# A change to a kernel

A Trainium2 kernel in Tile for eight cores. Each change is traced through the code before it is run; then its result is given, and at the end why.

## The inputs

From the reference program:

~~~python
kernel_name = 'mk_recurrent_d1_jaxref_r8_dbb3de'
_drawn_inputs = setup_float32
def setup_float32(seed: int=0):
    np.random.seed(seed)
    _w = jnp.asarray
    def _L0_attn_setup():
        import jax, jax.numpy as jnp
        import numpy as np
        D_MODEL, NUM_HEADS, D_HEAD, SEQ, BATCH = (128, 16, 64, 512, 1)
        key = jax.random.key(0)
        ks = jax.random.split(key, 5)
        scale = 1.0 / np.sqrt(D_MODEL)
        x = jax.random.normal(ks[0], (BATCH, SEQ, D_MODEL), dtype=jnp.float32)
        W_K = jax.random.normal(ks[1], (NUM_HEADS, D_HEAD, D_MODEL), dtype=jnp.float32) * scale
        W_Q = jax.random.normal(ks[2], (NUM_HEADS, D_HEAD, D_MODEL), dtype=jnp.float32) * scale
        W_V = jax.random.normal(ks[3], (NUM_HEADS, D_HEAD, D_MODEL), dtype=jnp.float32) * scale
        W_O = jax.random.normal(ks[4], (D_MODEL, NUM_HEADS * D_HEAD), dtype=jnp.float32) * scale
        return {'x': x, 'W_K': W_K, 'W_Q': W_Q, 'W_V': W_V, 'W_O': W_O}
    _L0_attn_in = _L0_attn_setup()
    def _L0_ffn_setup():
        import jax, jax.numpy as jnp
        import numpy as np
        HIDDEN = 128
        INTER = 512
        key = jax.random.key(0)
        k1, k2, k3, k4, k5 = jax.random.split(key, 5)
        hidden_states = jax.random.normal(k1, (4, 256, HIDDEN), dtype=jnp.float32)
        W1 = jax.random.normal(k2, (HIDDEN, INTER), dtype=jnp.float32) * (1.0 / np.sqrt(HIDDEN))
        b1 = jax.random.normal(k3, (INTER,), dtype=jnp.float32) * 0.02
        W2 = jax.random.normal(k4, (INTER, HIDDEN), dtype=jnp.float32) * (1.0 / np.sqrt(INTER))
        b2 = jax.random.normal(k5, (HIDDEN,), dtype=jnp.float32) * 0.02
        return {'hidden_states': hidden_states, 'W1': W1, 'b1': b1, 'W2': W2, 'b2': b2}
    _L0_ffn_in = _L0_ffn_setup()
    _d = {'L0_attn_x': _L0_attn_in['x'], 'L0_attn_W_K': _L0_attn_in['W_K'], 'L0_attn_W_Q': _L0_attn_in['W_Q'], 'L0_attn_W_V': _L0_attn_in['W_V'], 'L0_attn_W_O': _L0_attn_in['W_O'], 'L0_ffn_W1': _L0_ffn_in['W1'], 'L0_ffn_b1': _L0_ffn_in['b1'], 'L0_ffn_W2': _L0_ffn_in['W2'], 'L0_ffn_b2': _L0_ffn_in['b2']}
    _x0 = _d['L0_attn_x']
    _d['L0_attn_x'] = jax.random.normal(jax.random.fold_in(jax.random.key(0), 1), (4, 1024, 128), dtype=_x0.dtype)
    del _x0
    return _d
def setup_float32(seed=0):
    import zlib
    import numpy as np
    out = dict(_drawn_inputs(seed))
    spreads = {}
    factors = {'L0_ffn_b1': 8.0, 'L0_ffn_b2': 8.0}
    for name, (base, spread) in spreads.items():
        noise = np.random.default_rng([zlib.crc32(name.encode()), seed]).standard_normal(out[name].shape)
        drawn = base * np.exp(spread * noise) if base else spread * noise
        out[name] = jnp.asarray(drawn.astype(out[name].dtype))
    for name, factor in factors.items():
        out[name] = (out[name] * factor).astype(out[name].dtype)
    return out
def setup_inputs():
    return {k: jnp.asarray(v).astype(jnp.bfloat16) for k, v in setup_float32(0).items()}
~~~

## The kernel

This version passes the check below.

~~~python
import concourse.bass as bass
from concourse import mybir
from concourse.masks import make_identity
BF = mybir.dt.bfloat16
F32 = mybir.dt.float32
ACTF = mybir.ActivationFunctionType
ALU = mybir.AluOpType
ET = mybir.EngineType
def input_shard_spec():
    return {
        "L0_attn_x": (("core_a", "core_b"), None, None),
        "L0_attn_W_K": ("hbm", None, None),
        "L0_attn_W_Q": ("hbm", None, None),
        "L0_attn_W_V": ("hbm", None, None),
        "L0_attn_W_O": (None, "hbm"),
    }
def kernel(tc, ins, outs):
    nc = tc.nc
    x, out = ins["L0_attn_x"], outs[0]
    psum = bass.MemoryType.PSUM
    with (
        tc.tile_pool(name="const", bufs=1) as cp,
        tc.tile_pool(name="work", bufs=2) as wp,
        tc.tile_pool(name="pt", bufs=8) as ptp,
        tc.tile_pool(name="ps_s", bufs=3, space=psum) as ps_s,
        tc.tile_pool(name="ps_z", bufs=1, space=psum) as ps_z,
        tc.tile_pool(name="ps_m", bufs=1, space=psum) as ps_m,
        tc.manual_schedule(engines={ET.PE, ET.Activation}),
    ):
        xs = cp.tile([128, 8, 128], BF, name="xs")
        xv = x[0].rearrange("(t p) d -> p t d", p=128)
        nc.sync.dma_start(out=xs[:, 0:2], in_=xv[:, 0:2])
        wq = cp.tile([128, 4, 128], BF, name="wq")
        wk = cp.tile([128, 4, 128], BF, name="wk")
        wv = cp.tile([128, 4, 128], BF, name="wv")
        wo = cp.tile([128, 4, 128], BF, name="wo")
        def wview(w):
            return w[:, :, :].rearrange("n h d -> (n h) d").rearrange("(c p) d -> p c d", p=128)
        nc.scalar.dma_start(out=wq[:], in_=wview(ins["L0_attn_W_Q"]))
        nc.sync.dma_start(out=wk[:], in_=wview(ins["L0_attn_W_K"]))
        nc.sync.dma_start(out=xs[:, 2:8], in_=xv[:, 2:8])
        nc.scalar.dma_start(out=wv[:], in_=wview(ins["L0_attn_W_V"]))
        w1 = cp.tile([128, 4, 128], BF, name="w1")
        nc.sync.dma_start(out=w1[:], in_=ins["L0_ffn_W1"][:, :].rearrange("h (c i) -> h c i", c=4))
        w2 = cp.tile([128, 4, 128], BF, name="w2")
        nc.sync.dma_start(out=w2[:], in_=ins["L0_ffn_W2"][:, :].rearrange("(c i) h -> i c h", c=4))
        b1 = cp.tile([128, 4], BF, name="b1")
        b2 = cp.tile([128, 128], BF, name="b2")
        with nc.allow_non_contiguous_dma("small bias loads"):
            nc.sync.dma_start(out=b1[:], in_=ins["L0_ffn_b1"][:].rearrange("(c i) -> i c", c=4))
            nc.sync.dma_start(out=b2[:], in_=ins["L0_ffn_b2"][:].partition_broadcast(128))
        nc.sync.dma_start(out=wo[:], in_=ins["L0_attn_W_O"][:, :].rearrange("d (c f) -> d c f", c=4))
        ident = cp.tile([128, 128], BF, name="ident")
        make_identity(nc, ident[:])
        eps = cp.tile([128, 1], F32, name="eps")
        nc.vector.memset(eps[:], 1e-5)
        va = cp.tile([128, 8, 8, 65], BF, name="va")
        nc.gpsimd.memset(va[:, :, :, 64:65], 1.0)
        mv = cp.tile([128, 8, 2], F32, name="mv")
        std = cp.tile([128, 8], F32, name="std")
        rstd = cp.tile([128, 8], F32, name="rstd")
        xn = cp.tile([128, 8, 128], BF, name="xn")
        xh = cp.tile([128, 8, 128], F32, name="xh")
        def ln(t0, t1):
            for t in range(t0, t1):
                st = wp.tile([128, 6], F32, name="st", bufs=4)
                nc.vector.bn_stats(out=st[:], in_=xs[:, t])
                nc.vector.bn_aggr(out=mv[:, t], in_=st[:])
            nc.scalar.activation(std[:, t0:t1], mv[:, t0:t1, 1], ACTF.Sqrt, bias=eps[:])
            nc.vector.reciprocal(rstd[:, t0:t1], std[:, t0:t1])
            for t in range(t0, t1):
                nc.vector.tensor_scalar(
                    out=xn[:, t], in0=xs[:, t], scalar1=mv[:, t, 0:1], scalar2=rstd[:, t : t + 1],
                    op0=ALU.subtract, op1=ALU.mult,
                )
        ln(0, 2)
        ln(2, 8)
        wqT = cp.tile([128, 512], BF, name="wqT")
        wkT = cp.tile([128, 512], BF, name="wkT")
        wvT = cp.tile([128, 512], BF, name="wvT")
        woT = cp.tile([128, 4, 128], BF, name="woT")
        def wtrans(src, dst, scale=1.0, engine="act"):
            p = ps_s.tile([128, 4, 128], BF, name="wtp", tag="s")
            for c in range(4):
                nc.tensor.transpose(p[:, c], src[:, c], ident[:])
            p2 = p[:].rearrange("p c f -> p (c f)")
            if engine == "act":
                nc.scalar.activation(dst, p2, ACTF.Copy, scale=scale)
            else:
                nc.vector.tensor_scalar(out=dst, in0=p2, scalar1=scale, scalar2=None, op0=ALU.mult)
        xnT = cp.tile([128, 1024], BF, name="xnT")
        kq = cp.tile([128, 4, 2, 1024], BF, name="kq")
        def xtrans(jj):
            p = ps_m.tile([128, 256], BF, name="xtp", tag="m")
            for t in range(2):
                nc.tensor.transpose(p[:, t * 128 : t * 128 + 128], xn[:, 2 * jj + t], ident[:])
            nc.vector.tensor_copy(xnT[:, jj * 256 : jj * 256 + 256], p[:])
        def kqproj(c, jj):
            p = ps_m.tile([128, 2, 256], F32, name="kqp", tag="m")
            cols = slice(jj * 256, jj * 256 + 256)
            nc.tensor.matmul(p[:, 0], wkT[:, c * 128 : c * 128 + 128], xnT[:, cols], start=True, stop=True)
            nc.tensor.matmul(p[:, 1], wqT[:, c * 128 : c * 128 + 128], xnT[:, cols], start=True, stop=True)
            nc.vector.tensor_copy(kq[:, c, :, cols], p[:])
        def vproj(kt):
            p = ps_m.tile([128, 8, 64], F32, name="vp", tag="m")
            nc.tensor.matmul(p[:].rearrange("p h e -> p (h e)"), xnT[:, kt * 128 : kt * 128 + 128], wvT[:], start=True, stop=True)
            nc.vector.tensor_copy(va[:, kt, :, 0:64], p[:])
        hT = cp.tile([128, 4, 1024], BF, name="hT")
        g = cp.tile([128, 8, 128], F32, name="g")
        def ffn_h(jj, cc):
            p = ps_m.tile([128, 2, 256], F32, name="hp", tag="m")
            cols = slice(jj * 256, jj * 256 + 256)
            for k in range(2):
                nc.tensor.matmul(p[:, k], w1[:, 2 * cc + k], xnT[:, cols], start=True, stop=True)
            for k in range(2):
                nc.vector.tensor_scalar(
                    out=hT[:, 2 * cc + k, cols], in0=p[:, k], scalar1=b1[:, 2 * cc + k : 2 * cc + k + 1], scalar2=0.0,
                    op0=ALU.add, op1=ALU.max,
                )
        def ffn_y(jj):
            p = ps_m.tile([128, 2, 128], F32, name="yp", tag="m")
            for t in range(2):
                for k in range(4):
                    o = jj * 256 + t * 128
                    nc.tensor.matmul(p[:, t], hT[:, k, o : o + 128], w2[:, k], start=(k == 0), stop=(k == 3))
            y = wp.tile([128, 2, 128], F32, name="y")
            nc.vector.tensor_tensor(out=y[:], in0=p[:], in1=b2[:].unsqueeze(1).to_broadcast([128, 2, 128]), op=ALU.add)
            th = wp.tile([128, 2, 128], F32, name="th")
            nc.scalar.activation(th[:], y[:], ACTF.Tanh, scale=0.5)
            yt = wp.tile([128, 2, 128], F32, name="yt")
            nc.gpsimd.tensor_tensor(out=yt[:], in0=th[:], in1=y[:], op=ALU.mult)
            nc.gpsimd.tensor_tensor(out=g[:, 2 * jj : 2 * jj + 2], in0=yt[:], in1=y[:], op=ALU.add)
        units = []
        for jj in range(4):
            for c in range(4):
                units.append((jj, c, [2 * jj, 2 * jj + 1], True))
                for k in range(0, 2 * jj, 2):
                    units.append((jj, c, [k, k + 1], False))
        pts = {}
        def scores(u):
            jj, c, kts, diag = units[u]
            p = ps_s.tile([128, 2, 512], F32, name="sp", tag="s")
            for i, kt in enumerate(kts):
                q0 = 128 if (diag and i == 1) else 0
                n = 256 - q0
                for hh in range(2):
                    rows = slice(hh * 64, hh * 64 + 64)
                    nc.tensor.matmul(
                        p[:, hh, i * 256 : i * 256 + n],
                        kq[rows, c, 0, kt * 128 : kt * 128 + 128],
                        kq[rows, c, 1, jj * 256 + q0 : jj * 256 + 256],
                        start=(i == 0), stop=(i == 1), skip_group_check=True,
                    )
            pt = ptp.tile([128, 2, 512], BF, name="pt")
            w = 384 if diag else 512
            nc.scalar.activation(pt[:, :, 0:w], p[:, :, 0:w], ACTF.Exp, scale=0.125)
            if diag:
                v = pt[:].rearrange("p h (s q) -> p h s q", s=2)[:, :, :, 0:128]
                nc.gpsimd.affine_select(
                    out=v, in_=v, pattern=[[0, 2], [0, 2], [1, 128]], compare_op=ALU.is_ge, fill=0.0,
                    base=0, channel_multiplier=-1,
                )
            pts[u] = pt
        zps = {}
        zTs = {}
        rden = cp.tile([128, 64], F32, name="rden")
        def av(u):
            jj, c, kts, diag = units[u]
            first = diag
            last = u + 1 == len(units) or units[u + 1][3]
            if first:
                zps[jj, c] = ps_z.tile([128, 2, 2, 65], F32, name="zp", tag="z")
            z = zps[jj, c]
            pt = pts.pop(u)
            st = first
            for i, kt in enumerate(kts):
                for hh in range(2):
                    for t in range(2):
                        if diag and i == 1:
                            if t == 0:
                                continue
                            lhs = pt[:, hh, 256:384]
                        else:
                            lhs = pt[:, hh, i * 256 + t * 128 : i * 256 + t * 128 + 128]
                        nc.tensor.matmul(
                            z[:, t, hh], lhs, va[:, kt, 2 * c + hh], start=st, stop=last and i == 1,
                            skip_group_check=True,
                        )
                        st = False
            if last:
                zfin(jj, c)
        def zfin(jj, c):
            z = zps.pop((jj, c))
            r = rden[:, (jj * 4 + c) * 4 : (jj * 4 + c) * 4 + 4]
            nc.vector.reciprocal(r.rearrange("p (t h) -> p t h", t=2), z[:, :, :, 64])
            zs = wp.tile([128, 2, 2, 64], BF, name="zs", bufs=5)
            nc.vector.tensor_tensor(
                out=zs[:], in0=z[:, :, :, 0:64],
                in1=r.rearrange("p (t h) -> p t h", t=2).unsqueeze(3).to_broadcast([128, 2, 2, 64]), op=ALU.mult,
            )
            zTs[jj, c] = zs
        zTt = {}
        def ztrans(jj, c):
            zs = zTs.pop((jj, c))
            p = ps_m.tile([128, 256], BF, name="ztp", tag="m")
            for t in range(2):
                nc.tensor.transpose(p[:, t * 128 : t * 128 + 128], zs[:, t].rearrange("p h e -> p (h e)"), ident[:])
            zt = wp.tile([128, 256], BF, name="zt", bufs=8)
            nc.vector.tensor_copy(zt[:], p[:])
            zTt[jj, c] = zt
        def outproj(jj):
            p = ps_m.tile([128, 2, 128], F32, name="op", tag="m")
            for t in range(2):
                for c in range(4):
                    nc.tensor.matmul(p[:, t], zTt[jj, c][:, t * 128 : t * 128 + 128], woT[:, c], start=(c == 0), stop=(c == 3))
            sg = wp.tile([128, 2, 128], F32, name="sg")
            nc.vector.tensor_tensor(out=sg[:], in0=p[:], in1=g[:, 2 * jj : 2 * jj + 2], op=ALU.mult)
            mine = wp.tile([128, 256], BF, name="mine", bufs=4)
            nc.vector.tensor_tensor(
                out=mine[:].rearrange("p (t d) -> p t d", t=2), in0=sg[:], in1=xh[:, 2 * jj : 2 * jj + 2], op=ALU.add
            )
            every = wp.tile([128, 8, 256], BF, name="every", bufs=4)
            with tc.collective(replica_groups=[list(range(8))], shared_outs=[every[:]], sems=1) as cc:
                (recv,) = cc.sems
                inc = cc.remote_dma_broadcast_einops(every[:], mine[:], remote_sem=recv, repeat="R p f -> S p R f")
                cc.wait_inc(recv, inc, acquire=[every[:]])
            ob = wp.tile([128, 4, 256], BF, name="ob", bufs=2)
            ev = every[:].rearrange("p (b h) f -> p b h f", h=2)
            nc.vector.tensor_tensor(out=ob[:], in0=ev[:, :, 0], in1=ev[:, :, 1], op=ALU.add)
            for b in range(4):
                nc.sync.dma_start(
                    out=out[b, jj * 256 : jj * 256 + 256, :].rearrange("(t p) d -> p t d", p=128),
                    in_=ob[:, b].rearrange("p (t d) -> p t d", t=2),
                )
        wtrans(wq, wqT[:])
        wtrans(wk, wkT[:])
        xtrans(0)
        kqproj(0, 0)
        kqproj(1, 0)
        nc.vector.tensor_scalar(out=xh[:], in0=xs[:], scalar1=0.5, scalar2=None, op0=ALU.mult)
        fill = []
        fill.append((0, lambda: wtrans(wv, wvT[:], engine="dve")))
        fill.append((0, lambda: vproj(0)))
        fill.append((0, lambda: vproj(1)))
        fill.append((0, lambda: kqproj(2, 0)))
        fill.append((0, lambda: kqproj(3, 0)))
        need = {}
        def block_fill(jj):
            f = [lambda: xtrans(jj)]
            f += [lambda c=c: kqproj(c, jj) for c in range(4)]
            f += [lambda t=t: vproj(2 * jj + t) for t in range(2)]
            return f
        def ffn_fill(jj):
            return [lambda: ffn_h(jj, 0), lambda: ffn_h(jj, 1), lambda: ffn_y(jj)]
        queues = {
            0: [f for _, f in fill] + block_fill(1) + [lambda: wtrans(wo, woT[:].rearrange("p c f -> p (c f)"), scale=0.5, engine="dve")],
            1: ffn_fill(0) + block_fill(2) + ffn_fill(1),
            2: block_fill(3) + ffn_fill(2) + ffn_fill(3),
            3: [],
        }
        n = len(units)
        first_of = {jj: min(u for u in range(n) if units[u][0] == jj) for jj in range(4)}
        nvis = n // 2
        vis_block = [units[2 * v][0] for v in range(nvis)]
        pend_z = []
        for v in range(nvis + 1):
            if v < nvis:
                scores(2 * v)
                scores(2 * v + 1)
                jj = vis_block[v]
                left = sum(1 for w in range(v, nvis) if vis_block[w] == jj)
                q = queues[jj]
                k = -(-len(q) // left)
                todo, queues[jj] = q[:k], q[k:]
            else:
                todo = []
            head = todo[: (3 if v == 0 else 0)]
            for f in head:
                f()
            todo = todo[len(head):]
            zdone = []
            if v > 0:
                for u in (2 * v - 2, 2 * v - 1):
                    av(u)
                    if u + 1 == n or units[u + 1][3]:
                        zdone.append(units[u][:2])
            for f in todo:
                f()
            for jc in pend_z:
                ztrans(*jc)
                if jc[1] == 3:
                    outproj(jc[0])
            pend_z = zdone
        for jc in pend_z:
            ztrans(*jc)
            if jc[1] == 3:
                outproj(jc[0])
~~~

## The check

Each version is built for the chip and then run in the instruction-level simulator with its race detector on. The run must end, and the outputs must be finite and agree with the reference within bounds. A version can fail by a data race, a semaphore race, a deadlock, NaN or inf, wrong values, a read of memory that it has not written, or a refusal by the build. The simulator fills memory that was never written with NaN and refuses most reads of bytes that still belong to an earlier tile. Tile gives a tile its slot at its first write; tiles of one tag take their slots in the order in which the code first writes them, while other ready work may be reordered; a deadlock over slots is found when the kernel is built.

## Change 1, to the kernel above

~~~diff
--- before.py
+++ after.py
@@ -25,111 +25,126 @@
         tc.tile_pool(name="ps_s", bufs=3, space=psum) as ps_s,
         tc.tile_pool(name="ps_z", bufs=1, space=psum) as ps_z,
         tc.tile_pool(name="ps_m", bufs=1, space=psum) as ps_m,
-        tc.manual_schedule(engines={ET.PE, ET.Activation}),
+        tc.manual_schedule(engines={ET.PE, ET.Activation, ET.DVE}),
     ):
-        xs = cp.tile([128, 8, 128], BF, name="xs")
-        xv = x[0].rearrange("(t p) d -> p t d", p=128)
-        nc.sync.dma_start(out=xs[:, 0:2], in_=xv[:, 0:2])
+        xs = cp.tile([128, 4, 2, 128], BF, name="xs")
+        xv = x[0].rearrange("(j p t) d -> p j t d", p=128, t=2)
+        nc.sync.dma_start(out=xs[:, 0], in_=xv[:, 0])
         wq = cp.tile([128, 4, 128], BF, name="wq")
         wk = cp.tile([128, 4, 128], BF, name="wk")
         wv = cp.tile([128, 4, 128], BF, name="wv")
         wo = cp.tile([128, 4, 128], BF, name="wo")
         def wview(w):
-            return w[:, :, :].rearrange("n h d -> (n h) d").rearrange("(c p) d -> p c d", p=128)
-        nc.scalar.dma_start(out=wq[:], in_=wview(ins["L0_attn_W_Q"]))
-        nc.sync.dma_start(out=wk[:], in_=wview(ins["L0_attn_W_K"]))
-        nc.sync.dma_start(out=xs[:, 2:8], in_=xv[:, 2:8])
-        nc.scalar.dma_start(out=wv[:], in_=wview(ins["L0_attn_W_V"]))
+            return w[:, :, :].rearrange("n h d -> (n h) d").rearrange("(p c) d -> p c d", p=128)
+        nc.gpsimd.dma_start(out=wk[:], in_=wview(ins["L0_attn_W_K"]))
+        nc.sync.dma_start(out=wq[:], in_=wview(ins["L0_attn_W_Q"]))
+        for j in range(1, 4):
+            nc.sync.dma_start(out=xs[:, j], in_=xv[:, j])
+        nc.sync.dma_start(out=wv[:], in_=wview(ins["L0_attn_W_V"]))
         w1 = cp.tile([128, 4, 128], BF, name="w1")
         nc.sync.dma_start(out=w1[:], in_=ins["L0_ffn_W1"][:, :].rearrange("h (c i) -> h c i", c=4))
-        w2 = cp.tile([128, 4, 128], BF, name="w2")
-        nc.sync.dma_start(out=w2[:], in_=ins["L0_ffn_W2"][:, :].rearrange("(c i) h -> i c h", c=4))
         b1 = cp.tile([128, 4], BF, name="b1")
         b2 = cp.tile([128, 128], BF, name="b2")
         with nc.allow_non_contiguous_dma("small bias loads"):
             nc.sync.dma_start(out=b1[:], in_=ins["L0_ffn_b1"][:].rearrange("(c i) -> i c", c=4))
             nc.sync.dma_start(out=b2[:], in_=ins["L0_ffn_b2"][:].partition_broadcast(128))
+        w2 = cp.tile([128, 4, 128], BF, name="w2")
+        nc.sync.dma_start(out=w2[:], in_=ins["L0_ffn_W2"][:, :].rearrange("(c i) h -> i c h", c=4))
         nc.sync.dma_start(out=wo[:], in_=ins["L0_attn_W_O"][:, :].rearrange("d (c f) -> d c f", c=4))
+        eps = cp.tile([128, 1], F32, name="eps")
+        nc.vector.memset(eps[:], 1e-5)
         ident = cp.tile([128, 128], BF, name="ident")
         make_identity(nc, ident[:])
-        eps = cp.tile([128, 1], F32, name="eps")
-        nc.vector.memset(eps[:], 1e-5)
         va = cp.tile([128, 8, 8, 65], BF, name="va")
         nc.gpsimd.memset(va[:, :, :, 64:65], 1.0)
-        mv = cp.tile([128, 8, 2], F32, name="mv")
-        std = cp.tile([128, 8], F32, name="std")
-        rstd = cp.tile([128, 8], F32, name="rstd")
-        xn = cp.tile([128, 8, 128], BF, name="xn")
-        xh = cp.tile([128, 8, 128], F32, name="xh")
-        def ln(t0, t1):
-            for t in range(t0, t1):
-                st = wp.tile([128, 6], F32, name="st", bufs=4)
-                nc.vector.bn_stats(out=st[:], in_=xs[:, t])
-                nc.vector.bn_aggr(out=mv[:, t], in_=st[:])
-            nc.scalar.activation(std[:, t0:t1], mv[:, t0:t1, 1], ACTF.Sqrt, bias=eps[:])
-            nc.vector.reciprocal(rstd[:, t0:t1], std[:, t0:t1])
-            for t in range(t0, t1):
-                nc.vector.tensor_scalar(
-                    out=xn[:, t], in0=xs[:, t], scalar1=mv[:, t, 0:1], scalar2=rstd[:, t : t + 1],
+        mv = cp.tile([128, 4, 2, 2], F32, name="mv")
+        std = cp.tile([128, 4, 2], F32, name="std")
+        rstd = cp.tile([128, 4, 2], F32, name="rstd")
+        xn = cp.tile([128, 4, 2, 128], BF, name="xn")
+        xh = cp.tile([128, 4, 2, 128], F32, name="xh")
+        def ln_stat(j):
+            sts = []
+            for t in range(2):
+                st = wp.tile([128, 6], F32, name="st", bufs=8)
+                nc.vector.bn_stats(out=st[:], in_=xs[:, j, t])
+                sts.append(st)
+            for t in range(2):
+                nc.vector.bn_aggr(out=mv[:, j, t], in_=sts[t][:])
+        def ln_std(a, b):
+            nc.scalar.activation(std[:, a:b], mv[:, a:b, :, 1], ACTF.Sqrt, bias=eps[:])
+        def ln_rstd(a, b):
+            nc.vector.reciprocal(rstd[:, a:b], std[:, a:b])
+        def ln_norm(j, eng):
+            for t in range(2):
+                eng.tensor_scalar(
+                    out=xn[:, j, t], in0=xs[:, j, t], scalar1=mv[:, j, t, 0:1], scalar2=rstd[:, j, t : t + 1],
                     op0=ALU.subtract, op1=ALU.mult,
                 )
-        ln(0, 2)
-        ln(2, 8)
         wqT = cp.tile([128, 512], BF, name="wqT")
         wkT = cp.tile([128, 512], BF, name="wkT")
         wvT = cp.tile([128, 512], BF, name="wvT")
         woT = cp.tile([128, 4, 128], BF, name="woT")
-        def wtrans(src, dst, scale=1.0, engine="act"):
+        def wtrans(src, dst, scale=1.0, engine="act", il=True):
             p = ps_s.tile([128, 4, 128], BF, name="wtp", tag="s")
             for c in range(4):
                 nc.tensor.transpose(p[:, c], src[:, c], ident[:])
-            p2 = p[:].rearrange("p c f -> p (c f)")
+            d = dst.rearrange("d (p c) -> d c p", c=4) if il else dst.rearrange("d (c p) -> d c p", c=4)
             if engine == "act":
-                nc.scalar.activation(dst, p2, ACTF.Copy, scale=scale)
+                nc.scalar.activation(d, p[:], ACTF.Copy, scale=scale)
             else:
-                nc.vector.tensor_scalar(out=dst, in0=p2, scalar1=scale, scalar2=None, op0=ALU.mult)
+                nc.vector.tensor_scalar(out=d, in0=p[:], scalar1=scale, scalar2=None, op0=ALU.mult)
         xnT = cp.tile([128, 1024], BF, name="xnT")
         kq = cp.tile([128, 4, 2, 1024], BF, name="kq")
+        def evict(engine, dst, src):
+            if engine == "act":
+                nc.scalar.copy(dst, src)
+            else:
+                nc.vector.tensor_copy(dst, src)
         def xtrans(jj):
-            p = ps_m.tile([128, 256], BF, name="xtp", tag="m")
-            for t in range(2):
-                nc.tensor.transpose(p[:, t * 128 : t * 128 + 128], xn[:, 2 * jj + t], ident[:])
-            nc.vector.tensor_copy(xnT[:, jj * 256 : jj * 256 + 256], p[:])
-        def kqproj(c, jj):
-            p = ps_m.tile([128, 2, 256], F32, name="kqp", tag="m")
+            p = ps_m.tile([128, 2, 128], BF, name="xtp", tag="m")
+            for t in range(2):
+                nc.tensor.transpose(p[:, t], xn[:, jj, t], ident[:])
+            nc.vector.tensor_copy(
+                xnT[:, jj * 256 : jj * 256 + 256].rearrange("d (p t) -> d t p", t=2), p[:]
+            )
+        def kqproj(cs, jj, engine="dve"):
+            p = ps_s.tile([128, len(cs), 2, 256], F32, name="kqp", tag="s")
             cols = slice(jj * 256, jj * 256 + 256)
-            nc.tensor.matmul(p[:, 0], wkT[:, c * 128 : c * 128 + 128], xnT[:, cols], start=True, stop=True)
-            nc.tensor.matmul(p[:, 1], wqT[:, c * 128 : c * 128 + 128], xnT[:, cols], start=True, stop=True)
-            nc.vector.tensor_copy(kq[:, c, :, cols], p[:])
-        def vproj(kt):
-            p = ps_m.tile([128, 8, 64], F32, name="vp", tag="m")
-            nc.tensor.matmul(p[:].rearrange("p h e -> p (h e)"), xnT[:, kt * 128 : kt * 128 + 128], wvT[:], start=True, stop=True)
-            nc.vector.tensor_copy(va[:, kt, :, 0:64], p[:])
+            for i, c in enumerate(cs):
+                for k, w in enumerate((wkT, wqT)):
+                    nc.tensor.matmul(p[:, i, k], w[:, c * 128 : c * 128 + 128], xnT[:, cols], start=True, stop=True)
+            evict(engine, kq[:, cs[0] : cs[-1] + 1, :, cols], p[:])
+        def vproj(jj, engine="dve"):
+            p = ps_s.tile([128, 2, 8, 64], F32, name="vp", tag="s")
+            for t in range(2):
+                kt = 2 * jj + t
+                nc.tensor.matmul(p[:, t].rearrange("p h e -> p (h e)"), xnT[:, kt * 128 : kt * 128 + 128], wvT[:], start=True, stop=True)
+            evict(engine, va[:, 2 * jj : 2 * jj + 2, :, 0:64], p[:])
         hT = cp.tile([128, 4, 1024], BF, name="hT")
-        g = cp.tile([128, 8, 128], F32, name="g")
-        def ffn_h(jj, cc):
-            p = ps_m.tile([128, 2, 256], F32, name="hp", tag="m")
+        g = cp.tile([128, 4, 2, 128], F32, name="g")
+        def ffn_h(jj):
+            p = ps_s.tile([128, 4, 256], F32, name="hp", tag="s")
             cols = slice(jj * 256, jj * 256 + 256)
-            for k in range(2):
-                nc.tensor.matmul(p[:, k], w1[:, 2 * cc + k], xnT[:, cols], start=True, stop=True)
-            for k in range(2):
+            for k in range(4):
+                nc.tensor.matmul(p[:, k], w1[:, k], xnT[:, cols], start=True, stop=True)
+            for k in range(4):
                 nc.vector.tensor_scalar(
-                    out=hT[:, 2 * cc + k, cols], in0=p[:, k], scalar1=b1[:, 2 * cc + k : 2 * cc + k + 1], scalar2=0.0,
+                    out=hT[:, k, cols], in0=p[:, k], scalar1=b1[:, k : k + 1], scalar2=0.0,
                     op0=ALU.add, op1=ALU.max,
                 )
         def ffn_y(jj):
             p = ps_m.tile([128, 2, 128], F32, name="yp", tag="m")
             for t in range(2):
                 for k in range(4):
-                    o = jj * 256 + t * 128
-                    nc.tensor.matmul(p[:, t], hT[:, k, o : o + 128], w2[:, k], start=(k == 0), stop=(k == 3))
+                    hv = hT[:, k, jj * 256 : jj * 256 + 256].rearrange("i (p t) -> i t p", t=2)
+                    nc.tensor.matmul(p[:, t], hv[:, t], w2[:, k], start=(k == 0), stop=(k == 3))
             y = wp.tile([128, 2, 128], F32, name="y")
             nc.vector.tensor_tensor(out=y[:], in0=p[:], in1=b2[:].unsqueeze(1).to_broadcast([128, 2, 128]), op=ALU.add)
             th = wp.tile([128, 2, 128], F32, name="th")
             nc.scalar.activation(th[:], y[:], ACTF.Tanh, scale=0.5)
             yt = wp.tile([128, 2, 128], F32, name="yt")
             nc.gpsimd.tensor_tensor(out=yt[:], in0=th[:], in1=y[:], op=ALU.mult)
-            nc.gpsimd.tensor_tensor(out=g[:, 2 * jj : 2 * jj + 2], in0=yt[:], in1=y[:], op=ALU.add)
+            nc.gpsimd.tensor_tensor(out=g[:, jj], in0=yt[:], in1=y[:], op=ALU.add)
         units = []
         for jj in range(4):
             for c in range(4):
@@ -209,84 +224,90 @@
             nc.vector.tensor_copy(zt[:], p[:])
             zTt[jj, c] = zt
         def outproj(jj):
+            last = jj == 3
             p = ps_m.tile([128, 2, 128], F32, name="op", tag="m")
             for t in range(2):
                 for c in range(4):
-                    nc.tensor.matmul(p[:, t], zTt[jj, c][:, t * 128 : t * 128 + 128], woT[:, c], start=(c == 0), stop=(c == 3))
+                    zv = zTt[jj, c][:].rearrange("f (p t) -> f t p", t=2)
+                    nc.tensor.matmul(p[:, t], zv[:, t], woT[:, c], start=(c == 0), stop=(c == 3))
             sg = wp.tile([128, 2, 128], F32, name="sg")
-            nc.vector.tensor_tensor(out=sg[:], in0=p[:], in1=g[:, 2 * jj : 2 * jj + 2], op=ALU.mult)
+            nc.vector.tensor_tensor(out=sg[:], in0=p[:], in1=g[:, jj], op=ALU.mult)
             mine = wp.tile([128, 256], BF, name="mine", bufs=4)
-            nc.vector.tensor_tensor(
-                out=mine[:].rearrange("p (t d) -> p t d", t=2), in0=sg[:], in1=xh[:, 2 * jj : 2 * jj + 2], op=ALU.add
+            (nc.vector if last else nc.gpsimd).tensor_tensor(
+                out=mine[:].rearrange("p (t d) -> p t d", t=2), in0=sg[:], in1=xh[:, jj], op=ALU.add
             )
             every = wp.tile([128, 8, 256], BF, name="every", bufs=4)
             with tc.collective(replica_groups=[list(range(8))], shared_outs=[every[:]], sems=1) as cc:
                 (recv,) = cc.sems
                 inc = cc.remote_dma_broadcast_einops(every[:], mine[:], remote_sem=recv, repeat="R p f -> S p R f")
                 cc.wait_inc(recv, inc, acquire=[every[:]])
-            ob = wp.tile([128, 4, 256], BF, name="ob", bufs=2)
+            ob = wp.tile([128, 4, 256], BF, name="ob", bufs=4)
             ev = every[:].rearrange("p (b h) f -> p b h f", h=2)
-            nc.vector.tensor_tensor(out=ob[:], in0=ev[:, :, 0], in1=ev[:, :, 1], op=ALU.add)
-            for b in range(4):
-                nc.sync.dma_start(
-                    out=out[b, jj * 256 : jj * 256 + 256, :].rearrange("(t p) d -> p t d", p=128),
-                    in_=ob[:, b].rearrange("p (t d) -> p t d", t=2),
-                )
+            ov = out[:, jj * 256 : jj * 256 + 256, :].rearrange("b (p t) d -> p b (t d)", t=2)
+            hs = (slice(0, 2), slice(2, 4)) if last else (slice(0, 4),)
+            for h in hs:
+                (nc.vector if last else nc.gpsimd).tensor_tensor(out=ob[:, h], in0=ev[:, h, 0], in1=ev[:, h, 1], op=ALU.add)
+                nc.sync.dma_start(out=ov[:, h], in_=ob[:, h])
+        ln_stat(0)
+        ln_std(0, 1)
+        ln_stat(1)
+        ln_rstd(0, 1)
+        ln_norm(0, nc.vector)
+        wtrans(wk, wkT[:])
         wtrans(wq, wqT[:])
-        wtrans(wk, wkT[:])
+        ln_stat(2)
+        ln_stat(3)
+        ln_std(1, 4)
         xtrans(0)
-        kqproj(0, 0)
-        kqproj(1, 0)
-        nc.vector.tensor_scalar(out=xh[:], in0=xs[:], scalar1=0.5, scalar2=None, op0=ALU.mult)
-        fill = []
-        fill.append((0, lambda: wtrans(wv, wvT[:], engine="dve")))
-        fill.append((0, lambda: vproj(0)))
-        fill.append((0, lambda: vproj(1)))
-        fill.append((0, lambda: kqproj(2, 0)))
-        fill.append((0, lambda: kqproj(3, 0)))
-        need = {}
-        def block_fill(jj):
-            f = [lambda: xtrans(jj)]
-            f += [lambda c=c: kqproj(c, jj) for c in range(4)]
-            f += [lambda t=t: vproj(2 * jj + t) for t in range(2)]
-            return f
-        def ffn_fill(jj):
-            return [lambda: ffn_h(jj, 0), lambda: ffn_h(jj, 1), lambda: ffn_y(jj)]
-        queues = {
-            0: [f for _, f in fill] + block_fill(1) + [lambda: wtrans(wo, woT[:].rearrange("p c f -> p (c f)"), scale=0.5, engine="dve")],
-            1: ffn_fill(0) + block_fill(2) + ffn_fill(1),
-            2: block_fill(3) + ffn_fill(2) + ffn_fill(3),
-            3: [],
-        }
+        ln_rstd(1, 4)
+        kqproj([0, 1], 0)
+        for j in range(1, 4):
+            ln_norm(j, nc.gpsimd)
+        nc.gpsimd.tensor_scalar(out=xh[:], in0=xs[:], scalar1=0.5, scalar2=0.0, op0=ALU.mult, op1=ALU.add)
         n = len(units)
-        first_of = {jj: min(u for u in range(n) if units[u][0] == jj) for jj in range(4)}
+        ring = {0: [lambda: kqproj([2, 3], 0), lambda: kqproj([0, 1], 1), lambda: kqproj([2, 3], 1)]}
+        misc = {0: [lambda: xtrans(1)]}
+        for jj in (1, 2, 3):
+            ring[jj] = []
+            misc[jj] = []
+        ring[1] = [lambda: vproj(1), lambda: ffn_h(0), lambda: kqproj([0, 1], 2), lambda: kqproj([2, 3], 2), lambda: vproj(2)]
+        misc[1] = [lambda: xtrans(2), lambda: ffn_y(0)]
+        ring[2] = [lambda: ffn_h(1), lambda: ffn_h(2), lambda: kqproj([0, 1], 3), lambda: kqproj([2, 3], 3), lambda: vproj(3), lambda: ffn_h(3)]
+        misc[2] = [lambda: xtrans(3), lambda: ffn_y(1), lambda: ffn_y(2), lambda: ffn_y(3)]
         nvis = n // 2
         vis_block = [units[2 * v][0] for v in range(nvis)]
+        def take(qs, v):
+            if v >= nvis:
+                return []
+            jj = vis_block[v]
+            left = sum(1 for w in range(v, nvis) if vis_block[w] == jj)
+            k = -(-len(qs[jj]) // left)
+            todo, qs[jj] = qs[jj][:k], qs[jj][k:]
+            return todo
         pend_z = []
         for v in range(nvis + 1):
             if v < nvis:
                 scores(2 * v)
                 scores(2 * v + 1)
-                jj = vis_block[v]
-                left = sum(1 for w in range(v, nvis) if vis_block[w] == jj)
-                q = queues[jj]
-                k = -(-len(q) // left)
-                todo, queues[jj] = q[:k], q[k:]
-            else:
-                todo = []
-            head = todo[: (3 if v == 0 else 0)]
-            for f in head:
+            if v == 0:
+                wtrans(wv, wvT[:])
+                vproj(0, "act")
+            zdone = []
+            tm, tr = take(misc, v), take(ring, v)
+            for f in tm:
                 f()
-            todo = todo[len(head):]
-            zdone = []
-            if v > 0:
-                for u in (2 * v - 2, 2 * v - 1):
-                    av(u)
-                    if u + 1 == n or units[u + 1][3]:
-                        zdone.append(units[u][:2])
-            for f in todo:
+            for i in (2 * v - 2, 2 * v - 1):
+                if i >= 0:
+                    av(i)
+                    if i + 1 == n or units[i + 1][3]:
+                        zdone.append(units[i][:2])
+                if tr:
+                    tr.pop(0)()
+            for f in tr:
                 f()
             for jc in pend_z:
+                if jc == (0, 0):
+                    wtrans(wo, woT[:].rearrange("p c f -> p (c f)"), scale=0.5, engine="dve", il=False)
                 ztrans(*jc)
                 if jc[1] == 3:
                     outproj(jc[0])
~~~

### Trace

1. Hunks in the diff's order.
 - The schedule set gains `ET.DVE`.
 - `xs` becomes [128,4,2,128], loaded by `(j p t)`. `wview` becomes `(p c)`. `wk` moves to the gpsimd queue, `wq` and `wv` to sync.
 - `mv`, `std`, `rstd`, `xn`, `xh` gain a (j, t) shape. `ln` is split into four helpers; `st` has 8 bufs.
 - `wtrans` gets a strided eviction. `xtrans` writes a strided view of `xnT`.
 - `kqproj`, `vproj`, `ffn_h` become two-bank tiles on tag "s". `ffn_y` stays on "m" and reads `hT` strided.
 - `outproj` uses strided weights, gpsimd adds, `ob` bufs=4 and one or two output stores.
 - The driver is replaced: `ring` and `misc` queues, `take`, and new places for `wtrans(wv)`, `vproj(0)` and `wtrans(wo)`.

2. Token layout. `xs[p,j,t]` holds token 256j+2p+t. `xtrans` transposes `xn[:, jj, t]` to [d, p] and evicts through `"d (p t) -> d t p"`, so column 256jj+2p+t of `xnT` is natural token order. Scores, mask and `va[:, kt]` keep natural blocks.
 `zTt` is natural as well: block t of `ztrans` holds queries 128t to 128t+127. `zv[:, t]` then picks columns 2p+t, matching `g[:, jj]` and `xh[:, jj]`. The output view `"b (p t) d -> p b (t d)"` sends partition p to rows 2p and 2p+1. Consistent.

3. Weights. `wq[p,c]` is row 4p+c. `p[:, c]` is [d, p], and `d` is `"d (p c) -> d c p"`, so column 4p+c of `wqT` is row 4p+c. For `wo`, `il=False` gives `"d (c p) -> d c p"` with c contiguous blocks of 128, which matches `woT[:, c]`. Closed.

4. PSUM space. `kqp` is 2·2·256·4 = 4096 B, `vp` 2·8·64·4 = 4096 B, `hp` 4·256·4 = 4096 B; `sp` was already 4096 B. Three slots of two banks, plus one `z` and one `m`, make 8 banks.
 Every matmul output stays within one bank: `p[:, i, k]` is 1 KiB and `p[:, t]` of `vp` is 2 KiB. In `kqp` and `hp` two start=True outputs share a bank. The Trainium skill's PSUM page says the second start clears bits and not data, and nothing accumulates onto the first afterwards. Closed.

5. Operand legality. The new gpsimd compute is `ln_norm`, `xh`, `mine` and `ob`; its inputs are `xs`, `mv`, `rstd`, `sg`, `xh` and `every`, and its outputs `xn`, `xh`, `mine` and `ob`, all in SBUF. No gpsimd operand is in PSUM, which the skill's PSUM page forbids. `sg` reads PSUM on the Vector engine with one PSUM input. The strided stationary operands `hv[:, t]` and `zv[:, t]` step 2 elements along the free dimension, with partitions still in dim 0. `nc.scalar.copy` into `va[:, 0:2, :, 0:64]` has matching [128,2,8,64] shapes. Legal.

6. Startup order. `ln_stat(0)` writes `mv[:, 0]`, `ln_std(0,1)` reads it, and `ln_rstd(0,1)` and `ln_norm(0)` follow. `ln_std(1,4)` comes after `ln_stat(1)`, `(2)` and `(3)`. `ln_norm(1..3)` on gpsimd is written after `ln_rstd(1,4)`. `xtrans(0)` precedes `kqproj([0, 1], 0)`, which follows both weight transposes. All written before read.

7. Could the three "s" slots deadlock, now that DVE is in order as well? First writes run wk, wq, kqp, sp0, sp1, wv, vp and so on. Each slot's readers (`exp`, `evict`, the eviction in `wtrans`, the `hT` tensor_scalars) are written right behind their matmuls or transposes, before the slot's next tenant. A tenant therefore waits only on earlier code, and in-order PE, ACT and DVE agree with that order. No cycle appears.

8. Visits. Units per block are 4, 8, 12 and 16, so 40 units and 20 visits: block 0 is v=0..1, block 1 v=2..5, block 2 v=6..11, block 3 v=12..19.
 Block 0: `ring[0]` has 3 items over 2 visits. At v=0, ceil(3/2)=2: `kqproj([2,3],0)` and `kqproj([0,1],1)`, after `xtrans(1)` from `misc`. At v=1: `kqproj([2,3],1)`. Scores at v=1 need c=2,3 of block 0: written. Scores from v=2 need block 1: written.

9. Block 1. `ring[1]` has 5 items over 4 visits. v=2 takes 2 (`vproj(1)`, `ffn_h(0)`), v=3 `kqproj([0,1],2)`, v=4 `kqproj([2,3],2)`, v=5 `vproj(2)`. `misc[1]`: v=2 `xtrans(2)`, v=3 `ffn_y(0)`, with `ffn_h(0)` one visit earlier. `av(4)` at v=3 finds `va[:, 2:4]` written. Closed.

10. Block 2 is the point of interest: do the two queues stay in step? `left` is 6, 5, 4, 3, 2, 1 at v=6..11.
 `ring[2]` has 6 items, so exactly one per visit: v=6 `ffn_h(1)`, v=7 `ffn_h(2)`, v=8 `kqproj([0, 1], 3)`, v=9 `kqproj([2, 3], 3)`, v=10 `vproj(3)`, v=11 `ffn_h(3)`.
 `misc[2]` has 4 items. v=6: ceil(4/6)=1, `xtrans(3)`. v=7: ceil(3/5)=1, `ffn_y(1)`. v=8: ceil(2/4)=1, `ffn_y(2)`. v=9: ceil(1/3)=1, `ffn_y(3)`.
 `ffn_y(1)` and `ffn_y(2)` each follow their `ffn_h` by one visit. `ffn_y(3)` is issued at v=9, two visits before `ffn_h(3)` at v=11.

11. What does `ffn_y(3)` read? `hv = hT[:, k, jj * 256 : jj * 256 + 256]` with jj=3 is columns 768 to 1023 for all four k. The only writer of `hT` is `out=hT[:, k, cols]` in `ffn_h`. By v=9, `ffn_h(0)`, `(1)` and `(2)` have written columns 0 to 767. Nothing has written 768 to 1023, and `hT` is a bufs=1 tile of the const pool with no other writer.

12. Could scheduling rescue it? PE and DVE are both manually ordered, so the `yp` matmuls at v=9 come before the `hp` matmuls at v=11 on PE. The `hT` write at v=11 is tracked as a write after that read, so it waits for the read. Tile orders accesses as the code has them, so the read precedes its only producer on every schedule. It is ordered, hence not a race.

13. Consequence. The stationary operand is memory never written, which the simulator fills with NaN. If the read itself is not reported, NaN runs through `y`, `th`, `yt` and `g[:, 3]` into `mine` and the output of block 3.

14. Remaining places. In `outproj`, `mine`, `every` and `ob` have 4 slots for 4 calls, so no slot is reused. `wait_inc(recv, inc, acquire=[every[:]])` stands before the `ob` adds, whichever engine runs them. Each core's `mine` and its send precede its own wait in the same order on all cores. `wtrans(wo)` runs when pend_z reaches (0,0), before `outproj(0)` at (0,3). `xh` is complete before that. Nothing else fails.

15. Ranking: the certain fault is `ffn_y(3)` at v=9 reading `hT[:, :, 768:1024]` before `ffn_h(3)` at v=11. The forecast is a failure by a read of never-written memory, with NaN as the form it would take if only the values were noticed.

Verdict before the run: it reads memory that it has not written, or goes out of bounds (chance of passing: 3 in 100).

### Result

The version read memory that it had not written, or went out of bounds.

~~~text
concourse.bass_interp.WorkerFailure: Worker process crashed during simulation: 1 (exit code 1), 2 (exit code 1), 3 (exit code 1), 5 (exit code 1), 6 (exit code 1), 7 (exit code 1), 8 (exit code 1)
Worker 1 raised RuntimeError: Attempt to read data for sbuf tensor hT_155 (id: 29) accessed memory that's uninitialized
(The other workers' errors are in this exception's `raised`, and on stderr.)
~~~

## Trying a fix

Steps 10 and 11 found this fault: `hT_155` in the message is the const tile `hT`, whose columns 768 to 1023 `ffn_y(3)` reads at v=9, while `ffn_h(3)` stands last in `ring[2]`. A repair must issue that producer by v=8.

~~~diff
--- before.py
+++ after.py
@@ -273,5 +273,5 @@
         ring[1] = [lambda: vproj(1), lambda: ffn_h(0), lambda: kqproj([0, 1], 2), lambda: kqproj([2, 3], 2), lambda: vproj(2)]
         misc[1] = [lambda: xtrans(2), lambda: ffn_y(0)]
-        ring[2] = [lambda: ffn_h(1), lambda: ffn_h(2), lambda: kqproj([0, 1], 3), lambda: kqproj([2, 3], 3), lambda: vproj(3), lambda: ffn_h(3)]
+        ring[2] = [lambda: ffn_h(1), lambda: ffn_h(2), lambda: ffn_h(3), lambda: kqproj([0, 1], 3), lambda: kqproj([2, 3], 3), lambda: vproj(3)]
         misc[2] = [lambda: xtrans(3), lambda: ffn_y(1), lambda: ffn_y(2), lambda: ffn_y(3)]
         nvis = n // 2
~~~

`ffn_h(3)` now runs at v=8, after `xtrans(3)` at v=6 and before `ffn_y(3)` at v=9. The two `kqproj` calls move to v=9 and v=10, before the scores of v=12, and `vproj(3)` moves to v=11, before `av` reads its blocks at v=13. The item count and PSUM total stay the same. The remaining risk is a fault in the gpsimd work or the collective that the stopped run did not reach. Chance of passing: 88 in 100.

The patched version passed the check.

The run confirms that moving `ffn_h(3)` ahead cures the fault, and no later fault in the gpsimd work or the collective stopped it; it was not run on a chip. The patch keeps both lists and adds no ordering construct, but places `vproj(3)` at v=11, one visit later. "A repair must issue that producer by v=8" is too strong: `ffn_y(3)` could instead move into `misc[3]`, at v=12, behind the old place of `ffn_h(3)`.

## Why change 1 failed

Tile orders a read and a write of the same bytes as the code issues them. It does not move a read behind a producer that is issued later. The trace's step 12 applies this rule.

Before the change, `ffn_fill` put both `ffn_h` calls of a block ahead of its `ffn_y` in one queue, so draining that queue at any rate kept their order.

On a chip (not run) the matmul would take leftover SBUF bytes as the stationary operand, and the last token block would be wrong.

The trace in hindsight. The forecast was right. Step 10 decided it by running `take` separately on the two lists; steps 11 and 12, which found no other producer and no schedule that swaps the pair, hold as well. The result settles the doubt in step 13: the simulator reports the read itself, so NaN never has to reach an output. The first run stopped at that read and tested little of steps 7 and 14 beyond the build. The patched version ran to its end and passed, which agrees with their finding of no deadlock over slots and no other fault. No step rested on left-out lines.

To carry over. When one ordered work list is split into two lists drained at separate rates, compute the visit of each producer and consumer pair across the lists, the last pair included.
